# A change to a kernel

A Trainium2 kernel in raw Bass. Each change is traced through the code before it is run; then its result is given, and at the end why.

## The inputs

From the reference program:

~~~python
kernel_name = 'mk_adaln_d1_jaxref_r8_377d10'
_drawn_inputs = setup_inputs
def setup_inputs(seed: int=0):
    np.random.seed(seed)
    _w = jnp.asarray
    def _L0_attn_setup():
        import jax, jax.numpy as jnp
        import numpy as np
        B, T, C = (4, 512, 128)
        key = jax.random.key(seed)
        x = jax.random.normal(key, (B, T, C), dtype=jnp.float32)
        return {'x': x}
    _L0_attn_in = _L0_attn_setup()
    def _L0_ffn_setup():
        import jax, jax.numpy as jnp
        import numpy as np
        B, SEQ, D, E, F = (4, 128, 128, 8, 512)
        CAPACITY = 2
        key = jax.random.key(seed)
        ks = jax.random.split(key, 8)
        x = jax.random.normal(ks[0], (B, SEQ, D), jnp.float32)
        gate_weight = jax.random.normal(ks[1], (E, D), jnp.float32) * 0.006
        W1 = jax.random.normal(ks[2], (E, D, F), jnp.float32) * (1.0 / np.sqrt(D))
        b1 = jnp.zeros((E, F), jnp.float32)
        W2 = jax.random.normal(ks[3], (E, F, D), jnp.float32) * (1.0 / np.sqrt(F))
        b2 = jnp.zeros((E, D), jnp.float32)
        Ws1 = jax.random.normal(ks[4], (D, F), jnp.float32) * (1.0 / np.sqrt(D))
        bs1 = jnp.zeros((F,), jnp.float32)
        Ws2 = jax.random.normal(ks[5], (F, D), jnp.float32) * (1.0 / np.sqrt(F))
        bs2 = jnp.zeros((D,), jnp.float32)
        return {'x': x, 'gate_weight': gate_weight, 'W1': W1, 'b1': b1, 'W2': W2, 'b2': b2, 'Ws1': Ws1, 'bs1': bs1, 'Ws2': Ws2, 'bs2': bs2}
    _L0_ffn_in = _L0_ffn_setup()
    _L0_c = _w((lambda *s: np.random.randn(*s).astype(np.float32) * 0.05)(2, 128))
    _L0_wmod = _w((lambda *s: np.random.randn(*s).astype(np.float32) * 0.05)(128, 6 * 128) * 128 ** (-0.5))
    _d = {'L0_attn_x': _L0_attn_in['x'], 'L0_ffn_gate_weight': _L0_ffn_in['gate_weight'], 'L0_ffn_W1': _L0_ffn_in['W1'], 'L0_ffn_b1': _L0_ffn_in['b1'], 'L0_ffn_W2': _L0_ffn_in['W2'], 'L0_ffn_b2': _L0_ffn_in['b2'], 'L0_ffn_Ws1': _L0_ffn_in['Ws1'], 'L0_ffn_bs1': _L0_ffn_in['bs1'], 'L0_ffn_Ws2': _L0_ffn_in['Ws2'], 'L0_ffn_bs2': _L0_ffn_in['bs2'], 'L0_c': _L0_c, 'L0_wmod': _L0_wmod}
    _x0 = _d['L0_attn_x']
    _d['L0_attn_x'] = jax.random.normal(jax.random.fold_in(jax.random.key(seed), 1), (2, 2048, 128), dtype=_x0.dtype)
    del _x0
    return _d
def setup_inputs(seed=0):
    import zlib
    import numpy as np
    out = dict(_drawn_inputs(seed))
    spreads = {'L0_ffn_b1': (0.0, 2.0),
     'L0_ffn_b2': (0.0, 0.8),
     'L0_ffn_bs1': (0.0, 0.515),
     'L0_ffn_bs2': (0.0, 0.34)}
    factors = {}
    for name, (base, spread) in spreads.items():
        noise = np.random.default_rng([zlib.crc32(name.encode()), seed]).standard_normal(out[name].shape)
        drawn = base * np.exp(spread * noise) if base else spread * noise
        out[name] = jnp.asarray(drawn.astype(out[name].dtype))
    for name, factor in factors.items():
        out[name] = (out[name] * factor).astype(out[name].dtype)
    return out
~~~

## The kernel

This version passes the check below. Parts that the changes do not touch are left out, as marked.

~~~python
from contextlib import ExitStack
import numpy as np
import concourse.bass as bass
from concourse import mybir
ALU = mybir.AluOpType
ACT = mybir.ActivationFunctionType
F32 = mybir.dt.float32
I32 = mybir.dt.int32
U32 = mybir.dt.uint32
F16 = mybir.dt.float16
AX_X = mybir.AxisListType.X
P = 128
D = 128
F = 512
E = 8
NC = F // P
S = 4096
SEQ = 2048
BLK = 512
NB = S // BLK
NT = BLK // P
TOPK = 2 * S
EPS = 1e-5
RING = 6
NU = 2 * NB + E - 1
ROW = D + E + D
NPAD = BLK
XR = 10
AHEAD = 9
WR = 4
UMIN = TOPK // BLK
BITS = list(range(29, -1, -1))
LAG = 2
BIT0 = 2
BIT_AT = {BIT0 + i: i for i in range(len(BITS))}
H0 = max(BIT_AT) + 1
# ... lines 37 to 42 stand in the diff
TR = 5
CLOSE_AT = {21: 0, 23: 1, 25: 2, 27: 3, 29: 4, 31: 5, 33: 6, 35: 7}
PART0 = 5
PER_GAP = 2
ROWS_AT = {3: NB - 3, 5: NB - 2, 7: NB - 1}
def gathered(v):
    return min(max(NT * AHEAD + PER_GAP * (v + 1), NT * (v + 5)), NT * NU)
SEMS = """ld_cst ld_uc ld_rows ld_x0 ld_x1 ld_x2 ld_x3 ld_x4 ld_x5 ld_x6 ld_x7 ld_wmod ld_ws ld_inv
ld_wu0 ld_wu1 ld_wu2 ld_wu3 ld_xg0 ld_xg1 ld_xg2 ld_xg3 ld_xg4 ld_xg5 ld_xg6 ld_xg7 ld_xg8 ld_xg9
st_gb st_z st_ht0 st_ht1 st_sc st_out0 st_out1 st_sc0 st_sc1
# ... lines 53 to 59 stand in the diff
    return v + 2 if v or s >= NT // 2 else 1
def on_step(s):
    if 0 <= s < GS0:
        return s
    if UNIT1 <= s < UNIT1 + NC * NU:
        return s - UNIT1 + GS0
    return None
def adaln_moe(nc, x, gw, w1, b1, w2, b2, ws1, bs1, ws2, bs2, c_in, wmod, consts, ucon, icon, inv, out):
    rows_dram = nc.dram_tensor("rows_scratch", [S + NPAD, ROW], F32, kind="Internal").ap()
    with ExitStack() as ctx:
        def sb(name, shape, dt=F32):
            return ctx.enter_context(nc.sbuf_tensor(name, shape, dt))
        def ps(name):
            return ctx.enter_context(nc.psum_tensor(name, [P, BLK], F32))
        M = {n: ctx.enter_context(nc.semaphore("s_" + n)) for n in SEMS}
        CST = sb("CST", [P, 3 * P])
        IDENT, TRI, ONES = CST[:, 0:P], CST[:, P:2 * P], CST[:, 2 * P:3 * P]
        UC = sb("UC", [P, NU + E + NT * NU + NT])
        IC = sb("IC", [P, BLK + 2], F16)
        UIOTA, E8 = UC[:, 0:NU], UC[:, NU:NU + E]
        SIG = UC[:, NU + E:NU + E + NT * NU]
        PADR = UC[:, NU + E + NT * NU:NU + E + NT * NU + NT]
# ... lines 82 to 87 stand in the diff
        WMOD = sb("WMOD", [P, 6 * D])
        ROWS = sb("ROWS", [P, P])
        COL = sb("COL", [P, 55 + SEQ // P])
        B1, B2, GWC, INVT = COL[:, 0:36], COL[:, 36:45], COL[:, 47:55], COL[:, 55:55 + SEQ // P]
        DCA, DCB = sb("DCA", [P, 2, P]), sb("DCB", [P, 2, P])
        CBR = sb("CBR", [P, 2, P])
        XW = sb("XW", [P, NB * BLK])
        X = XW[:, :].rearrange("p (b t c) -> p b t c", b=NB, t=NT)
        WU = XW[:, :].rearrange("p (k s) -> p k s", k=WR)
        R1 = sb("R1", [P, XR * NT * ROW])
        XN = R1[:, 0:1024].rearrange("p (k t c) -> p k t c", k=2, t=NT)
        XN2 = R1[:, 1024:2048].rearrange("p (k t c) -> p k t c", k=2, t=NT)
        CT = R1[:, 2048:3072].rearrange("p (k s) -> p k s", k=2)
        XG = R1[:, :].rearrange("p (k t c) -> p k t c", k=XR, t=NT)
        X2 = sb("X2", [P, NB, BLK])
        H2F = sb("H2F", [P, S])
        HT = sb("HT", [P, 2, BLK])
        HF = sb("HF", [P, RING, BLK])
        TMP = sb("TMP", [P, TR, BLK])
        SHO = sb("SHO", [P, 2, BLK])
        XT = sb("XT", [P, 2, BLK])
        YE = sb("YE", [P, 2, BLK])
        YO = sb("YO", [P, 2, NT, P])
        GBC = sb("GBC", [P, 2, D])
        SM = sb("SM", [P, 48])
# ... lines 113 to 115 left out
        SGN = SM[:, 14:18].rearrange("p (h k) -> p h k", h=2)
        MX = SM[:, 18:22].rearrange("p (h k) -> p h k", h=2)
        GG = SM[:, 22:26].rearrange("p (h k) -> p h k", h=2)
        OP = SM[:, 26:30].rearrange("p (h k) -> p h k", h=2)
        CA, CB, GBS = SM[:, 30:32], SM[:, 32:34], SM[:, 34:36]
        NHALF = SM[:, 36:40]
        KR, EXPT = SM[:, 40:41], SM[:, 41:42]
        C1, SB2, GBV = OP[:, 1, :], MODv[:, 1, 0:2], GG[:, 1, :]
        ST = sb("ST", [P, 2, NB, NT, 6])
        MV = sb("MV", [P, 2, NB, NT, 2])
        VE = sb("VE", [P, 2, NB, NT])
        NM = sb("NM", [P, 2, NB, NT])
        RS = sb("RS", [P, 2, NB, 2, NT])
        PW = sb("PW", [P, NB, NT])
        RED = sb("RED", [P, 3, NB * NT])
        EX = sb("EX", [P, NB * NT * E])
        SCT = sb("SCT", [P, NB * NT * E])
        TK = sb("TK", [P, 5 * 256 + 2])
        SEL, GT, RK = (TK[:, i * 256:(i + 1) * 256] for i in range(3))
        EQ0, EQ = TK[:, 768:1024], TK[:, 769:1025]
# ... lines 136 to 146 stand in the diff
        EIDI = sb("EIDI", [P, NU], I32)
        USED = sb("USED", [P, 1], I32)
        UTI = sb("UTI", [P, 2, E], I32)
        IDXB = sb("IDXB", [P, NU, NT], U32)
        STC = sb("STC", [P, 2])
        DQ = sb("DQ", [P, 2, P + 1], F16)
        HM = sb("HM", [P, 2, 2, BLK], F16)
        CNB = sb("CNB", [P, 4, NT])
        GJ = sb("GJ", [P, P])
        CB1, CB2 = sb("CB1", [P, 2, NC]), sb("CB2", [P, 3, 1])
        GTM, GT4 = sb("GTM", [P, NT, E]), sb("GT4", [P, 2, NT])
        UB = [ps("U0"), ps("U1")]
        YB = [ps("Y0"), ps("Y1")]
        RB = [ps("R0"), ps("R1b"), ps("R2")]
        LG = ps("LG")
        TOKA = PART0 * NT
        def when(eng, v, used):
            return eng.If(used > v) if v >= UMIN else ExitStack()
        def down_weights(g):
            u, c = g // NC, g % NC
            w = WS if u < NB else WU[:, (u - NB) % WR, :]
            return w[:, F + c * P:F + (c + 1) * P]
        def sync(eng):
            def load_x(b):
                src = x[b * BLK:(b + 1) * BLK, :].rearrange("(t p) c -> p t c", p=P)
# ... lines 172 to 189 left out
            for q in range(NT):
                eng.dma_start(INV[:, q, :],
                              inv[0, q * BLK:(q + 1) * BLK].partition_broadcast(P)).then_inc(M["ld_inv"], 16)
# ... lines 193 to 205 left out
            for n in range(2):
                eng.dma_start(rows_dram[n * S // 2:(n + 1) * S // 2, D + E:ROW].rearrange("(t p) c -> p t c", p=P),
                              GBC[:, n, :].unsqueeze(1).to_broadcast([P, S // 2 // P, D])).then_inc(M["st_gb"], 16)
            for b in range(NB):
                eng.wait_ge(M["a_ht"], b + 1)
                eng.dma_start(rows_dram[b * BLK:(b + 1) * BLK, 0:D].rearrange("(t p) c -> p t c", p=P),
                              HT[:, b % 2, :].rearrange("p (t c) -> p t c", t=NT)).then_inc(M[f"st_ht{b % 2}"], 16)
            eng.wait_ge(M["v_sc"], 2)
            eng.dma_start(rows_dram[0:S, D:D + E].rearrange("(t p) e -> p t e", p=P),
                          SCT[:, :].rearrange("p (t e) -> p t e", e=E)).then_inc(M["st_sc"], 16)
            for s in range(NSTEP):
                if s in CLOSE_AT:
                    b = CLOSE_AT[s]
                    eng.wait_ge(M["v_out"], b + 1)
                    eng.dma_start(out[b * BLK:(b + 1) * BLK, :].rearrange("(t p) c -> p t c", p=P),
# ... lines 221 to 230 left out
        def scalar(eng):
# ... lines 232 to 238 left out
            eng.wait_ge(M["v_cols"], 1)
# ... lines 240 to 250 left out
            def ratio(q):
                eng.wait_ge(M["ld_inv"], 16 * NT)
                eng.activation(INV[:, q, :], INV[:, q, :], ACT.Identity, bias=ONES[:, 0:1],
# ... lines 254 to 262 left out
            def affine2(b):
                n = b // 4
                bank = RB[1] if b < NB - 1 else RB[2]
                eng.wait_ge(M["pe_t4"], b + 1)
                eng.wait_ge(M["v_mod"], 9)
                eng.activation(H2F[:, b * BLK:(b + 1) * BLK], bank[:, :], ACT.Identity, bias=SB2[:, n:n + 1],
                               scale=C1[:, n:n + 1]).then_inc(M["a_h2f"], 1)
            def rows_out(b):
# ... lines 271 to 273 left out
                eng.activation(HT[:, b % 2, :], RB[2][:, :], ACT.Copy).then_inc(M["a_ht"], 1)
            def expo(part):
                lo, hi = (0, TOKA * E) if part == 0 else (TOKA * E, NB * NT * E)
                eng.wait_ge(M["v_sub"], part + 1)
                eng.activation(EX[:, lo:hi], EX[:, lo:hi], ACT.Exp).then_inc(M["a_exp"], 1)
            norm1(0)
            for j in range(NB):
# ... lines 281 to 284 left out
                if j == 2:
                    eng.wait_ge(M["pe_gbc"], 1)
                    eng.activation(GBC[:, :, :].rearrange("p n c -> p (n c)"), RB[2][:, 0:2 * P],
# ... lines 288 to 295 left out
                if j == 0:
# ... lines 297 to 299 left out
                    eng.activation(CBR[:, :, :].rearrange("p n c -> p (n c)"), RB[1][:, 0:2 * P],
# ... lines 301 to 323 left out
            def copy_x(v):
                with when(eng, v, used):
# ... lines 326 to 328 left out
                    eng.activation(XT[:, v % 2, :], RB[0][:, :], ACT.Copy).then_inc(M["a_xh"], 1)
# ... lines 330 to 338 left out
            for s in range(NSTEP):
# ... lines 340 to 348 left out
                if s == (H0 + K_DQ) // 2:
                    eng.wait_ge(M["pe_dq"], 1)
                    eng.wait_ge(M["v_stc"], 1)
                    eng.activation(DQ[:, :, 0:P], RB[2][:, 0:256].rearrange("p (k q) -> p k q", k=2),
# ... lines 353 to 364 left out
        def vector(eng):
            seq = {"v_tk": 0, "v_st": 0, "v_ds": 0, "v_ix": 0}
            def step(name, ins):
                ins.then_inc(M[name], 1)
                seq[name] += 1
                return seq[name]
            def stats(k, b, src, done):
                for t in range(NT):
                    n = step("v_st", eng.bn_stats(ST[:, k, b, t, :], src[:, t, :]))
                eng.wait_ge(M["v_st"], n)
# ... lines 375 to 377 left out
            def stats1(b):
                eng.wait_ge(M[f"ld_x{b}"], 16)
                stats(0, b, X[:, b, :, :], "v_ag1")
            def stats2(b):
                eng.wait_ge(M["v_x2"], b + 1)
                stats(1, b, X2[:, b, :].rearrange("p (t c) -> p t c", t=NT), "v_ag2")
            def norm1(b):
                eng.wait_ge(M["g_rs1"], b + 1)
                eng.wait_ge(M["v_ag1"], b + 1)
# ... lines 387 to 389 left out
                eng.tensor_scalar(XN[:, b % 2, t, :], X[:, b, t, :], MV[:, 0, b, t, 0:1], RS[:, 0, b, 0, t:t + 1],
                                  ALU.subtract, ALU.mult).then_inc(M["v_xn"], 1)
            def norm2_last():
                b = NB - 1
                eng.wait_ge(M["v_ag2"], NB)
                eng.wait_ge(M["g_pw2"], NB)
                eng.wait_ge(M["pe_t4"], NB - 2)
                for t in range(NT):
                    m = eng.tensor_scalar(XN2[:, b % 2, t, :], X2[:, b, t * P:(t + 1) * P], MV[:, 1, b, t, 0:1],
                                          RS[:, 1, b, 0, t:t + 1], ALU.subtract, ALU.mult)
                m.then_inc(M["v_xn2"], 1)
            def keep_x2(b):
# ... lines 402 to 404 left out
                eng.tensor_tensor(X2[:, b, :].rearrange("p (t c) -> p t c", t=NT),
                                  YB[b % 2][:, :].rearrange("p (t c) -> p t c", t=NT),
                                  CBR[:, n, :].unsqueeze(1).to_broadcast([P, NT, P]), ALU.add).then_inc(M["v_x2"], 1)
            def prefix(b):
                init = 0.0 if b % 4 == 0 else CT[:, (b - 1) % 2, BLK - 1:BLK]
                eng.wait_ge(M["pe_t1"], b + 1)
                if b:
                    eng.wait_ge(M["v_ct"], b)
                if b % 4:
                    eng.wait_ge(M["a_rat"], b % 4)
                else:
                    eng.wait_ge(M["v_rat"], 1)
                if b >= 2:
                    eng.wait_ge(M["pe_t3"], b - 1)
                eng.tensor_tensor_scan(CT[:, b % 2, :], INV[:, b % 4, :], UB[b % 2][:, :], init, ALU.mult,
                                       ALU.add).then_inc(M["v_ct"], 1)
            def modulation():
                eng.wait_ge(M["pe_mod"], 1)
                eng.tensor_copy(MOD, UB[1][:, 0:12]).then_inc(M["v_mod"], 1)
                eng.wait_ge(M["v_mod"], 1)
                eng.tensor_scalar(SGN, MODv[:, :, 4:6], 0.0, 2.0, ALU.is_ge, ALU.mult).then_inc(M["v_mod"], 1)
                eng.wait_ge(M["v_mod"], 2)
                eng.tensor_scalar(SGN, SGN, 1.0, None, ALU.subtract).then_inc(M["v_mod"], 1)
                eng.wait_ge(M["v_mod"], 3)
                eng.tensor_tensor(MX, SGN, MODv[:, :, 4:6], ALU.mult).then_inc(M["v_mod"], 1)
                eng.tensor_scalar(OP, MODv[:, :, 2:4], 1.0, None, ALU.add).then_inc(M["v_mod"], 1)
                eng.wait_ge(M["v_mod"], 5)
                eng.scalar_tensor_tensor(GG, MX, 0.25, SGN, ALU.max, ALU.mult).then_inc(M["v_mod"], 1)
                eng.wait_ge(M["v_mod"], 6)
                eng.tensor_tensor(CA, GG[:, 0, :], OP[:, 0, :], ALU.mult).then_inc(M["v_mod"], 1)
                eng.tensor_tensor(CB, GG[:, 0, :], MODv[:, 0, 0:2], ALU.mult).then_inc(M["v_mod"], 1)
                eng.tensor_scalar(GBS, GG[:, 1, :], B2[:, 8:9], None, ALU.mult).then_inc(M["v_mod"], 1)
            def diagonals():
                eng.wait_ge(M["v_mod"], 9)
                eng.wait_ge(M["ld_cst"], 16)
                for n in range(2):
                    eng.tensor_scalar(DCA[:, n, :], IDENT, CA[:, n:n + 1], None, ALU.mult).then_inc(M["v_dg"], 1)
                    eng.tensor_scalar(DCB[:, n, :], IDENT, CB[:, n:n + 1], None, ALU.mult).then_inc(M["v_dg"], 1)
            def softmax(part, half):
                t0, t1 = (0, TOKA) if part == 0 else (TOKA, NB * NT)
                n = t1 - t0
                logits = LG[:, 0:n * E] if part == 0 else RB[0][:, 0:n * E]
# ... lines 447 to 450 left out
                if half == 0:
                    eng.wait_ge(M["pe_lg"], NB if part else PART0)
                    k = step("v_tk", eng.tensor_reduce(mx, logits, AX_X, ALU.max))
                    eng.wait_ge(M["v_tk"], k)
                    eng.tensor_tensor(ex, logits, mx.unsqueeze(2).to_broadcast([P, n, E]),
                                      ALU.subtract).then_inc(M["v_sub"], 1)
                    return
                eng.wait_ge(M["a_exp"], part + 1)
                k = step("v_tk", eng.tensor_reduce(sm, ex, AX_X, ALU.add))
                eng.wait_ge(M["v_tk"], k)
                k = step("v_tk", eng.reciprocal(rc, sm))
                eng.wait_ge(M["v_tk"], k)
                eng.tensor_tensor(sc, ex, rc.unsqueeze(2).to_broadcast([P, n, E]), ALU.mult).then_inc(M["v_sc"], 1)
            stats1(0)
            eng.wait_ge(M["pe_cols"], 1)
            eng.tensor_copy(COL[:, :], UB[0][:, 0:55 + SEQ // P]).then_inc(M["v_cols"], 1)
# ... lines 467 to 470 left out
            diagonals()
            eng.wait_ge(M["ld_inv"], 16 * NT)
            eng.tensor_scalar(INV[:, 0, :], INV[:, 0, :], -1.0, 1.0, ALU.mult, ALU.add).then_inc(M["v_rat"], 1)
            eng.wait_ge(M["v_rat"], 1)
            for j in range(NB):
                if j + 1 < NB:
                    norm1(j + 1)
                prefix(j)
                if j == 1:
                    for n in range(2):
                        eng.tensor_scalar(TMP[:, 0, n * P:(n + 1) * P], IDENT, GG[:, 1, n:n + 1], None,
                                          ALU.mult).then_inc(M["v_gbd"], 1)
                if j:
                    stats2(j - 1)
                if j + 3 < NB:
                    stats1(j + 3)
                keep_x2(j)
            stats2(NB - 1)
            softmax(0, 0)
            norm2_last()
# ... lines 491 to 496 stand in the diff
            softmax(1, 1)
            used = None
            def count(i):
                eng.wait_ge(M["v_cand"], i + 1)
                eng.tensor_scalar(GT, SCT[:, :], C_I.bitcast(F32), None, ALU.is_ge, ALU.add,
                                  accum_out=CNT[:, i % 2:i % 2 + 1]).then_inc(M["v_cnt"], 1)
            def bit(i):
                eng.wait_ge(M["pe_sum"], i + 1)
                eng.wait_ge(M["v_tk"], seq["v_tk"])
                n = step("v_tk", eng.tensor_scalar(M_I, LG[:, 256 + i % 2:257 + i % 2], float(TOPK),
                                                   float(1 << BITS[i]), ALU.is_ge, ALU.mult))
                eng.wait_ge(M["v_tk"], n)
                if BITS[i]:
                    eng.wait_ge(M["v_cnt"], i + 1)
                    eng.scalar_tensor_tensor(C_I, M_I, 1 << (BITS[i] - 1), T_I, ALU.bitwise_or,
                                             ALU.bitwise_or).then_inc(M["v_cand"], 1)
                    count(i + 1)
                step("v_tk", eng.tensor_tensor(T_I, T_I, M_I, ALU.bitwise_or))
            def close(b):
                eng.wait_ge(M["pe_out"], b + 1)
                eng.wait_ge(M["v_x2"], b + 1)
                if b >= 2:
                    eng.wait_ge(M[f"st_out{b % 2}"], 16 * (b // 2))
                eng.tensor_tensor(SHO[:, b % 2, :], RB[1][:, :], X2[:, b, :], ALU.add).then_inc(M["v_out"], 1)
            def ties(k):
                TF = T_I.bitcast(F32)
                ones = ONES[:, 0:1].to_broadcast([P, 256])
                if k == K_MASK:
# ... lines 525 to 550 stand in the diff
                    first = CX[:, 0:256].rearrange("p (e t) -> p e t", e=E)
# ... lines 552 to 572 stand in the diff
                                      OFF.unsqueeze(2).to_broadcast([P, E, NB * NT]), ALU.add).then_inc(M["v_dq"], 1)
                    eng.wait_ge(M["v_dq"], 1)
                    eng.tensor_tensor(EQ, GT, CUM, ALU.add).then_inc(M["v_dq"], 1)
                    eng.tensor_copy(USED[:, :], UE[:, E - 1:E]).then_inc(M["v_used"], 1)
                elif k == K_DQ:
                    eng.wait_ge(M["pe_stc"], 1)
                    eng.tensor_copy(STC[:, :], LG[:, 0:256].rearrange("p (k q) -> p k q",
                                                                      k=2)[:, :, 0]).then_inc(M["v_stc"], 1)
                    idx_mask(0)
                    eng.tensor_tensor(CMP[:, :, :], UE.unsqueeze(1).to_broadcast([P, NU, E]),
                                      UIOTA.unsqueeze(2).to_broadcast([P, NU, E]), ALU.is_le).then_inc(M["v_eid"], 1)
                    eng.wait_ge(M["v_eid"], 1)
                    eng.tensor_reduce(EIDF[:, :], CMP[:, :, :], AX_X, ALU.add).then_inc(M["v_eid"], 1)
                    eng.wait_ge(M["v_eid"], 2)
                    eng.tensor_scalar(EIDF[:, :], EIDF[:, :], float(E - 1), None, ALU.min).then_inc(M["v_eid"], 1)
                    eng.wait_ge(M["v_eid"], 3)
                    eng.tensor_copy(EIDI[:, :], EIDF[:, :]).then_inc(M["v_eid"], 1)
                elif k == K_IDX:
                    idx_count(0)
                    eng.tensor_tensor(OH[:, :, :], EIDF[:, :].unsqueeze(2).to_broadcast([P, NU, E]),
                                      E8.unsqueeze(1).to_broadcast([P, NU, E]), ALU.is_equal).then_inc(M["v_oh"], 1)
                if k in MASK_AT:
                    idx_mask(MASK_AT[k])
                elif k - 2 in MASK_AT:
                    idx_count(MASK_AT[k - 2])
            def idx_mask(v):
                with when(eng, v, used):
                    eng.wait_ge(M["v_stc"], 1)
                    if v >= 2:
# ... lines 602 to 607 stand in the diff
                    m.then_inc(M["v_hm"], 1)
            def idx_count(v):
                bank = RB[2]
                c0, c1, c2, c3 = (CNB[:, i, :] for i in range(4))
                tiles = bank[:, 0:(NT - 1) * (P + 1)].rearrange("p (s q) -> p s q", s=NT - 1)[:, :, P]
                with when(eng, v, used):
                    eng.wait_ge(M["pe_idx"], v + 1)
# ... lines 615 to 620 stand in the diff
                                eng.wait_ge(M["v_ix"], n)
                            at = bank[:, s * (P + 1):s * (P + 1) + P] if s < NT - 1 else LG[:, 0:P]
                            n = step("v_ix", eng.tensor_scalar(GJ[:, :], at, SIG[:, i:i + 1], None, ALU.is_le,
                                                               ALU.add, accum_out=c0[:, s:s + 1]))
# ... lines 625 to 642 stand in the diff
                with when(eng, v, used):
                    eng.wait_ge(M["v_eid"], 4)
                    if v >= 2:
                        eng.wait_ge(M["a_gelu"], NC * (NB + v - 2) + NC)
                    r = eng.value_load(EIDI[0:1, v:v + 1], min_val=0, max_val=E - 1)
                    a = B1[:, 0:E * NC].rearrange("p (e c) -> p e c", e=E)[:, bass.ds(r, 1), :]
                    eng.tensor_copy(CB1[:, k, :], a.rearrange("p a n -> p (a n)")).then_inc(M["v_cb1"], 1)
                    if v >= 3:
                        eng.wait_ge(M["a_ye"], v - 2)
                    eng.tensor_copy(CB2[:, v % 3, :], B2[:, bass.ds(r, 1)]).then_inc(M["v_cb2"], 1)
            def yo(v):
                k, r = v % 2, v % XR
                with when(eng, v, used):
                    eng.wait_ge(M[f"ld_xg{r}"], 64 * (v // XR + 1))
                    eng.wait_ge(M["v_oh"], 1)
                    if v:
                        eng.wait_ge(M["v_gt"], 2 * v)
                    eng.tensor_tensor(GTM[:, :, :], XG[:, r, :, D:D + E],
                                      OH[:, v, :].unsqueeze(1).to_broadcast([P, NT, E]),
                                      ALU.mult).then_inc(M["v_gt"], 1)
# ... lines 663 to 665 left out
                    eng.tensor_reduce(GT4[:, k, :], GTM[:, :, :], AX_X, ALU.add).then_inc(M["v_gt"], 1)
# ... lines 667 to 670 left out
                    for t in range(NT):
                        m = eng.scalar_tensor_tensor(YO[:, k, t, :], RB[1][:, t * P:(t + 1) * P], GT4[:, k, t:t + 1],
                                                     XG[:, r, t, D + E:ROW], ALU.mult, ALU.mult)
# ... lines 674 to 679 left out
            eng.wait_ge(M["v_sc"], 2)
# ... lines 681 to 702 left out
        def gpsimd(eng):
            eng.memset(NHALF, -0.5).then_inc(M["g_half"], 1)
            eng.memset(ON16[:, :], 1.0).then_inc(M["g_tr"], 1)
            eng.memset(ZERO[:, :], 0.0).then_inc(M["g_zero"], 1)
            used = None
            def rstd1(b):
                eng.wait_ge(M["v_ag1"], b + 1)
                eng.wait_ge(M["g_half"], 1)
                eng.tensor_scalar(VE[:, 0, b, :], MV[:, 0, b, :, 1], 1.0, EPS, ALU.mult, ALU.add).then_inc(M["g_ve1"], 1)
                eng.tensor_scalar(NM[:, 0, b, :], MV[:, 0, b, :, 0], -1.0, 0.0, ALU.mult, ALU.add).then_inc(M["g_nm1"], 1)
# ... lines 713 to 715 left out
                eng.wait_ge(M["v_cols"], 1)
                eng.tensor_tensor(RS[:, 0, b, 0, :], PW[:, b, :], INVT[:, NT * (b % 4):NT * (b % 4) + NT],
                                  ALU.mult).then_inc(M["g_sc1"], 1)
                eng.wait_ge(M["g_sc1"], b + 1)
                eng.wait_ge(M["g_nm1"], b + 1)
                eng.tensor_tensor(RS[:, 0, b, 1, :], NM[:, 0, b, :], RS[:, 0, b, 0, :], ALU.mult).then_inc(M["g_rs1"], 1)
            def rstd2(b):
                eng.wait_ge(M["v_ag2"], b + 1)
                eng.tensor_scalar(VE[:, 1, b, :], MV[:, 1, b, :, 1], 1.0, EPS, ALU.mult, ALU.add).then_inc(M["g_ve2"], 1)
                if b < NB - 1:
                    eng.tensor_scalar(NM[:, 1, b, :], MV[:, 1, b, :, 0], -1.0, 0.0, ALU.mult,
                                      ALU.add).then_inc(M["g_nm2"], 1)
                eng.wait_ge(M["g_ve2"], b + 1)
                eng.tensor_tensor(RS[:, 1, b, 0, :], VE[:, 1, b, :], NHALF, ALU.pow).then_inc(M["g_pw2"], 1)
                if b == NB - 1:
                    return
                eng.wait_ge(M["g_pw2"], b + 1)
                eng.wait_ge(M["g_nm2"], b + 1)
                eng.tensor_tensor(RS[:, 1, b, 1, :], NM[:, 1, b, :], RS[:, 1, b, 0, :], ALU.mult).then_inc(M["g_rs2"], 1)
            rstd1(0)
            rstd1(1)
            eng.wait_ge(M["ld_cst"], 16)
            eng.tensor_copy(TR16[:, :], TRI).then_inc(M["g_tr"], 1)
            eng.tensor_scalar(NEGI[:, :], IDENT, -1.0, 0.0, ALU.mult, ALU.add).then_inc(M["g_tr"], 1)
            rstd1(2)
            for j in range(NB):
                if j:
                    rstd2(j - 1)
                if j + 3 < NB:
                    rstd1(j + 3)
# ... lines 746 to 751 stand in the diff
                        eng.wait_ge(M["v_idx"], listed(v, s))
                    if s == 0:
                        if v >= XR:
                            eng.wait_ge(M["v_yo"], v - XR + 1)
                            eng.wait_ge(M["pe_xt"], v - XR + 1)
                        else:
                            eng.wait_ge(M["st_sc"], 16)
                            eng.wait_ge(M["st_ht0"], 16 * (NB // 2))
                            eng.wait_ge(M["st_ht1"], 16 * (NB // 2))
                            eng.wait_ge(M["st_gb"], 32)
                            eng.wait_ge(M["st_z"], 80)
                    eng.indirect_dma_start(
                        XG[:, v % XR, s, :], None, rows_dram,
                        bass.IndirectOffsetOnAxis(ap=IDXB[:, v, s:s + 1], axis=0)).then_inc(M[f"ld_xg{v % XR}"], 16)
            def scatter(v):
                with when(eng, v, used):
                    eng.wait_ge(M["v_yo"], v + 1)
                    if v:
                        eng.wait_ge(M[f"st_sc{(v - 1) % 2}"], 64 * ((v - 1) // 2 + 1))
                    else:
                        eng.wait_ge(M["st_out0"], 16 * (NB // 2))
                        eng.wait_ge(M["st_out1"], 16 * (NB // 2))
                    for s in range(NT):
                        eng.indirect_dma_start(
                            out, bass.IndirectOffsetOnAxis(ap=IDXB[:, v, s:s + 1], axis=0), YO[:, v % 2, s, :], None,
                            compute_op=ALU.add).then_inc(M[f"st_sc{v % 2}"], 16)
# ... lines 778 to 788 left out
        def tensor(eng):
            used = None
            def transposes(bank, src):
                for t in range(NT):
                    m = eng.transpose(bank[:, t * P:(t + 1) * P], src(t), IDENT)
# ... lines 794 to 797 left out
            eng.transpose(UB[0][:, 0:nr], ROWS[0:nr, :], IDENT[0:nr, 0:nr]).then_inc(M["pe_cols"], 1)
# ... lines 799 to 803 left out
            def turn_x(b):
                eng.wait_ge(M["a_xn"], b + 1)
                eng.wait_ge(M["v_xn"], b + 1)
                if b >= 2:
                    eng.wait_ge(M["v_ct"], b - 1)
                elif b == 1:
                    eng.wait_ge(M["v_mod"], 1)
                else:
                    eng.wait_ge(M["v_cols"], 1)
                transposes(UB[b % 2], lambda t: XN[:, b % 2, t, :]).then_inc(M["pe_t1"], 1)
            def add_x(b):
                if b >= 2:
                    eng.wait_ge(M["v_x2"], b - 1)
                eng.matmul(YB[b % 2][:, :], IDENT, X[:, b, :, :].rearrange("p t c -> p (t c)"), start=True, stop=False)
            def add_means(b):
                n = b // 4
                eng.wait_ge(M["v_dg"], 4)
                eng.wait_ge(M["v_ct"], b + 1)
# ... lines 822 to 825 left out
            def turn_xn2(b):
# ... lines 827 to 830 left out
                else:
                    eng.wait_ge(M["v_xn2"], 1)
                    eng.wait_ge(M["a_ht"], NB - 3)
                transposes(RB[1] if b < NB - 1 else RB[2], lambda t: XN2[:, b % 2, t, :]).then_inc(M["pe_t4"], 1)
            def logits(b):
                eng.wait_ge(M["a_h2f"], b + 1)
                for t in range(NT):
                    j = (b * NT + t) * E
                    o = LG[:, j:j + E] if b < PART0 else RB[0][:, j - TOKA * E:j - TOKA * E + E]
                    m = eng.matmul(o, H2F[:, b * BLK + t * P:b * BLK + (t + 1) * P], GWC, start=True, stop=True)
                m.then_inc(M["pe_lg"], 1)
            def turn_h2(b):
# ... lines 843 to 849 left out
                transposes(RB[2], lambda t: H2F[:, b * BLK + t * P:b * BLK + (t + 1) * P]).then_inc(M["pe_t6"], 1)
            turn_x(0)
            add_x(0)
            eng.wait_ge(M["v_dg"], 4)
            eng.matmul(RB[1][:, 0:2 * P], ONES, DCB[:, :, :].rearrange("p n c -> p (n c)"), start=True,
                       stop=True).then_inc(M["pe_cbr"], 1)
            for j in range(NB):
# ... lines 857 to 863 left out
                if j == 2:
                    eng.wait_ge(M["v_gbd"], 2)
                    eng.matmul(RB[2][:, 0:2 * P], ONES, TMP[:, 0, 0:2 * P], start=True,
# ... lines 867 to 871 left out
            def up(g):
                u, c = g // NC, g % NC
                bank = UB[g % 2]
                if g >= 2:
                    eng.wait_ge(M["a_gelu"], g - 1)
                else:
                    eng.wait_ge(M["v_ct"], NB)
                if u < NB:
                    eng.wait_ge(M["a_h2f"], u + 1)
                    eng.wait_ge(M["ld_ws"], 32)
                    eng.matmul(bank[:, :], WS[:, c * P:(c + 1) * P], H2F[:, u * BLK:(u + 1) * BLK], start=True,
# ... lines 883 to 887 left out
                eng.matmul(bank[:, :], WU[:, v % WR, c * P:(c + 1) * P], XT[:, v % 2, :], start=True,
# ... lines 889 to 895 left out
            def down(g):
                u, c = g // NC, g % NC
                bank = YB[u % 2]
# ... lines 899 to 903 left out
                if c == 0:
                    if u < 2:
                        eng.wait_ge(M["v_x2"], NB - 1 + u)
                    elif u - 2 < NB:
                        eng.wait_ge(M["a_sh"], u - 1)
                    else:
                        eng.wait_ge(M["a_ye"], u - 2 - NB + 1)
                eng.matmul(bank[:, :], down_weights(g), HF[:, g % RING, :], start=c == 0,
                           stop=c == NC - 1).then_inc(M["pe_dn"], 1)
            def bit(i):
                eng.wait_ge(M["v_cnt"], i + 1)
                eng.wait_ge(M["g_tr"], 2)
                eng.matmul(LG[:, 256 + i % 2:257 + i % 2], ON16[:, :], CNT[:, i % 2:i % 2 + 1], start=True,
                           stop=True).then_inc(M["pe_sum"], 1)
            def close(b):
                eng.wait_ge(M["a_sh"], b + 1)
                if b:
                    eng.wait_ge(M["v_out"], b)
                else:
                    eng.wait_ge(M["a_h2f"], NB)
# ... lines 924 to 941 stand in the diff
                    eng.wait_ge(M["v_dq"], 2)
                    eng.wait_ge(M["a_ht"], NB)
                    eng.wait_ge(M["g_tr"], 3)
                    for h in range(2):
                        o = RB[2][:, h * P:(h + 1) * P]
                        eng.matmul(o, EQ[:, h * P:(h + 1) * P], IDENT, start=True, stop=False)
                        m = eng.matmul(o, EQ0[:, h * P:(h + 1) * P], NEGI[:, :], start=False, stop=True)
                    m.then_inc(M["pe_dq"], 1)
                elif k == K_IDX:
                    idx_mm(0)
                elif k - 1 in MASK_AT:
                    idx_mm(MASK_AT[k - 1])
            def idx_mm(v):
                with when(eng, v, used):
                    eng.wait_ge(M["v_hm"], v + 1)
                    if v:
                        eng.wait_ge(M["v_gread"], 2 * v)
                    else:
                        eng.wait_ge(M["a_dq"], 1)
                        eng.wait_ge(M["v_stc"], 1)
                        eng.wait_ge(M["g_tr"], 4)
                    for s in range(NT):
                        o = RB[2][:, s * (P + 1):(s + 1) * (P + 1)] if s < NT - 1 else LG[:, 0:P + 1]
# ... lines 965 to 968 left out
            def xt(v):
                with when(eng, v, used):
# ... lines 971 to 975 left out
                    transposes(RB[0], lambda t: XG[:, v % XR, t, 0:D]).then_inc(M["pe_xt"], 1)
            def yt(v):
                with when(eng, v, used):
# ... lines 979 to 981 left out
                    else:
                        eng.wait_ge(M["v_out"], NB)
                    transposes(RB[1], lambda t: YE[:, v % 2, t * P:(t + 1) * P]).then_inc(M["pe_yt"], 1)
# ... lines 985 to 1028 left out
def kernel(**inputs):
# ... lines 1030 to 1047 left out
    icon = _np.zeros((P, BLK + 2), _np.float16)
    icon[:, 0:BLK] = _np.arange(BLK)
    step = _np.full(2 * P, P, _np.float16)
    step[::NB * NT] = -P * (NB * NT - 1)
    step[0] = 0
    icon[:, BLK:] = step.reshape(2, P).T
# ... lines 1054 to 1062 left out
~~~

## The check

Each version is built for the chip and then run in the instruction-level simulator with its race detector on. The run must end, and the outputs must be finite and agree with the reference within bounds. A version can fail by a data race, a semaphore race, a deadlock, NaN or inf, wrong values, a read of memory that it has not written, or a refusal by the build. The simulator fills memory that was never written with NaN and refuses most reads of bytes that still belong to an earlier tile.

## Change 1, to the kernel above

~~~diff
--- before.py
+++ after.py
@@ -37,6 +37,7 @@
 GS0 = NC * NB
 UNIT1 = GS0
 NSTEP = UNIT1 + NC * (NU + 3)
+FAR = 32768.0
 K_MASK, K_TIE, K_CUM, K_DQ, K_IDX = 0, 1, 2, 5, 6
 MASK_AT = {K_IDX - 2 + 4 * v: v for v in range(1, AHEAD)}
 LOAD_AT = {(H0 + K_IDX) // 2 + 1 + 3 * i: i for i in range(WR)}
@@ -53,7 +54,7 @@
 pe_cols pe_mod pe_gbc pe_cbr pe_t1 pe_t3 pe_t4 pe_t6 pe_lg pe_up pe_dn pe_out pe_sum pe_tie pe_cum pe_dq
 pe_idx pe_xt pe_yt pe_stc
 a_sil a_gbc a_rat a_cbr a_xn a_xn2 a_h2f a_ht a_exp a_gelu a_sh a_dq a_xh a_ye
-v_cols v_mod v_gbd v_dg v_st v_ag1 v_ag2 v_xn v_xn2 v_rat v_ct v_x2 v_sub v_sc v_tk v_cnt v_cand v_mask v_tie v_sel v_out
+v_cols v_mod v_gbd v_dg v_st v_ag1 v_ag2 v_xn v_xn2 v_rat v_ct v_x2 v_sub v_sc v_tk v_cnt v_cand v_mask v_kr v_tie v_sel v_out
 v_ds v_dq v_stc v_eid v_oh v_used v_hm v_idx v_ix v_gread v_cb1 v_cb2 v_gt v_yo v_zero
 g_tr g_half g_zero g_ve1 g_nm1 g_pw1 g_sc1 g_rs1 g_ve2 g_nm2 g_pw2 g_rs2""".split()
 def listed(v, s):
@@ -82,6 +83,7 @@
         IOTA, DT = IC[:, 0:BLK], IC[:, BLK:BLK + 2]
         TR16 = sb("TR16", [P, P], F16)
         ON16 = sb("ON16", [P, P], F16)
+        NON16, NTR16, NFAR = sb("NON16", [P, P], F16), sb("NTR16", [P, P], F16), sb("NFAR", [P, P], F16)
         ZERO = sb("ZERO", [P, BLK])
         INV = sb("INV", [P, NT, BLK])
         WS = sb("WS", [P, 2 * F])
@@ -136,11 +138,15 @@
         CX = TK[:, 1025:1282]
         NEGI = sb("NEGI", [P, P])
         CNT = sb("CNT", [P, 2], F16)
+        GEM, GTM16 = sb("GEM", [P, 256], F16), sb("GTM16", [P, 256], F16)
         TIE = sb("TIE", [P, 256], F16)
+        PADM = sb("PADM", [P, NT])
         TI = sb("TI", [P, 4], I32)
         T_I, C_I, M_I = TI[:, 0:1], TI[:, 1:2], TI[:, 2:3]
         EX8 = sb("EX8", [P, 4, E])
-        NE, UT, UE, OFF = (EX8[:, i, :] for i in range(4))
+        OFF = EX8[:, 0, :]
+        UEX = sb("UEX", [P, E + 1])
+        UE, UE0 = UEX[:, 1:E + 1], UEX[:, 0:E]
         CMP = sb("CMP", [P, NU, E])
         OH = sb("OH", [P, NU, E])
         EIDF = sb("EIDF", [P, NU])
@@ -491,6 +497,7 @@
             softmax(0, 1)
             eng.memset(EQ0[:, 0:1], 0.0).then_inc(M["v_zero"], 1)
             eng.memset(CX[:, 0:1], 0.0).then_inc(M["v_zero"], 1)
+            eng.memset(UEX[:, 0:1], 0.0).then_inc(M["v_zero"], 1)
             step("v_tk", eng.memset(T_I, 0))
             eng.memset(C_I, 1 << BITS[0]).then_inc(M["v_cand"], 1)
             softmax(1, 0)
@@ -525,26 +532,23 @@
                     eng.wait_ge(M["v_tk"], seq["v_tk"])
                     eng.wait_ge(M["v_cnt"], len(BITS))
                     by_expert = SCT[:, :].rearrange("p (t e) -> p e t", e=E)
-                    eng.tensor_scalar(TIE[:, :].rearrange("p (e t) -> p e t", e=E), by_expert, TF, None,
-                                      ALU.is_equal).then_inc(M["v_mask"], 1)
-                    eng.tensor_scalar(GT.rearrange("p (e t) -> p e t", e=E), by_expert, TF, None, ALU.is_gt, ALU.add,
-                                      accum_out=CNT[:, 0:1]).then_inc(M["v_mask"], 1)
+                    eng.tensor_scalar(GEM[:, :].rearrange("p (e t) -> p e t", e=E), by_expert, TF, None,
+                                      ALU.is_ge).then_inc(M["v_mask"], 1)
+                    eng.tensor_scalar(GTM16[:, :].rearrange("p (e t) -> p e t", e=E), by_expert, TF, None, ALU.is_gt,
+                                      ALU.add, accum_out=CNT[:, 0:1]).then_inc(M["v_mask"], 1)
                 elif k == K_TIE:
                     bank = RB[0]
-                    eng.wait_ge(M["pe_tie"], 1)
-                    eng.wait_ge(M["v_zero"], 2)
+                    eng.wait_ge(M["pe_tie"], 2)
+                    eng.wait_ge(M["v_zero"], 3)
                     eng.tensor_tensor_scan(CX[:, 1:257], ones, bank[:, 256:512], 0.0, ALU.mult,
                                            ALU.add).then_inc(M["v_tie"], 1)
-                    eng.wait_ge(M["pe_tie"], 2)
-                    n = step("v_tk", eng.tensor_scalar(KR, LG[:, 260:261], -1.0, float(TOPK), ALU.mult, ALU.add))
+                    eng.tensor_scalar(KR, LG[:, 260:261], -1.0, float(TOPK) - FAR, ALU.mult,
+                                      ALU.add).then_inc(M["v_kr"], 1)
                     eng.wait_ge(M["v_tie"], 1)
-                    eng.tensor_tensor(RK, CX[:, 0:256], bank[:, 0:256], ALU.add).then_inc(M["v_tie"], 1)
-                    eng.wait_ge(M["v_tie"], 2)
-                    eng.wait_ge(M["v_tk"], seq["v_tk"])
-                    n = step("v_tk", eng.scalar_tensor_tensor(SEL, RK, KR, TIE[:, :], ALU.is_le, ALU.mult))
-                    eng.wait_ge(M["v_tk"], n)
-                    eng.wait_ge(M["v_mask"], 2)
-                    eng.tensor_tensor(TIE[:, :], SEL, GT, ALU.add).then_inc(M["v_sel"], 1)
+                    eng.wait_ge(M["v_kr"], 1)
+                    eng.wait_ge(M["pe_tie"], 3)
+                    eng.scalar_tensor_tensor(TIE[:, :], RB[1][:, 0:256], KR, CX[:, 0:256], ALU.subtract,
+                                             ALU.is_le).then_inc(M["v_sel"], 1)
                 elif k == K_CUM:
                     bank = RB[0]
                     TOT, CUM = bank[:, 0:256], bank[:, 256:512]
@@ -552,21 +556,16 @@
                     eng.wait_ge(M["pe_cum"], 1)
                     n = step("v_ds", eng.tensor_tensor_scan(CX[:, 1:257], ones, TOT, 0.0, ALU.mult, ALU.add))
                     eng.wait_ge(M["v_ds"], n)
-                    n = step("v_ds", eng.tensor_tensor(NE, CX[:, 1:257].rearrange("p (e t) -> p e t", e=E)[:, :, NB * NT - 1],
-                                                       first[:, :, 0], ALU.subtract))
-                    eng.wait_ge(M["v_ds"], n)
-                    n = step("v_ds", eng.tensor_scalar(UTI[:, 0, :], NE, 1.0, float(BLK - 1), ALU.mult, ALU.add))
+                    last = CX[:, 1:257].rearrange("p (e t) -> p e t", e=E)[:, :, NB * NT - 1]
+                    n = step("v_ds", eng.scalar_tensor_tensor(UTI[:, 0, :], last, float(BLK - 1), first[:, :, 0],
+                                                              ALU.add, ALU.subtract))
                     eng.wait_ge(M["v_ds"], n)
                     n = step("v_ds", eng.tensor_scalar(UTI[:, 1, :], UTI[:, 0, :], 9, None, ALU.logical_shift_right))
                     eng.wait_ge(M["v_ds"], n)
-                    n = step("v_ds", eng.tensor_scalar(UT, UTI[:, 1, :], 1.0, None, ALU.max))
-                    eng.wait_ge(M["v_ds"], n)
-                    n = step("v_ds", eng.tensor_tensor_scan(UE, ONES[:, 0:1].to_broadcast([P, E]), UT, 0.0,
+                    n = step("v_ds", eng.tensor_tensor_scan(UE, ONES[:, 0:1].to_broadcast([P, E]), UTI[:, 1, :], 0.0,
                                                             ALU.mult, ALU.add))
                     eng.wait_ge(M["v_ds"], n)
-                    n = step("v_ds", eng.tensor_tensor(OFF, UE, UT, ALU.subtract))
-                    eng.wait_ge(M["v_ds"], n)
-                    n = step("v_ds", eng.scalar_tensor_tensor(OFF, OFF, float(BLK), first[:, :, 0],
+                    n = step("v_ds", eng.scalar_tensor_tensor(OFF, UE0, float(BLK), first[:, :, 0],
                                                               ALU.mult, ALU.subtract))
                     eng.wait_ge(M["v_ds"], n)
                     eng.tensor_tensor(GT.rearrange("p (e t) -> p e t", e=E), first,
@@ -602,6 +601,7 @@
                         eng.wait_ge(M["pe_idx"], v - 1)
                     else:
                         eng.wait_ge(M["ld_uc"], 32)
+                        eng.wait_ge(M["g_tr"], 8)
                     for ch in range(2):
                         m = eng.tensor_scalar(HM[:, v % 2, ch, :], IOTA, STC[:, ch:ch + 1], float(-BLK * v),
                                               ALU.subtract, ALU.is_ge)
@@ -615,6 +615,12 @@
                     for lo, hi in ((0, 2), (2, NT)) if v == 0 else ((0, NT),):
                         if v or lo:
                             eng.wait_ge(M["v_idx"], listed(v, lo) - 1)
+                        mid = min(hi, NT - 1)
+                        n = step("v_ix", eng.tensor_tensor(c2[:, lo:mid], PADM[:, lo:mid], tiles[:, lo:mid],
+                                                           ALU.subtract))
+                        if hi == NT:
+                            n = step("v_ix", eng.tensor_tensor(c2[:, mid:hi], PADM[:, mid:hi], LG[:, P:P + 1],
+                                                               ALU.subtract))
                         for s in range(lo, hi):
                             i = NT * v + s
                             if s > lo:
@@ -625,18 +631,16 @@
                         eng.wait_ge(M["v_ix"], n)
                         if hi < NT:
                             n = step("v_ix", eng.tensor_tensor(c1[:, lo:hi], c0[:, lo:hi], tiles[:, lo:hi], ALU.add))
-                            eng.wait_ge(M["v_ix"], n)
                         else:
-                            eng.tensor_tensor(c1[:, lo:NT - 1], c0[:, lo:NT - 1], tiles[:, lo:NT - 1],
+                            eng.tensor_tensor(c1[:, lo:mid], c0[:, lo:mid], tiles[:, lo:mid],
                                               ALU.add).then_inc(M["v_gread"], 1)
-                            eng.tensor_tensor(c1[:, NT - 1:NT], c0[:, NT - 1:NT], LG[:, P:P + 1],
+                            eng.tensor_tensor(c1[:, mid:hi], c0[:, mid:hi], LG[:, P:P + 1],
                                               ALU.add).then_inc(M["v_gread"], 1)
-                            eng.wait_ge(M["v_gread"], 2 * v + 2)
-                        n = step("v_ix", eng.tensor_tensor(c2[:, lo:hi], PADR[:, lo:hi], c1[:, lo:hi], ALU.subtract))
-                        eng.wait_ge(M["v_ix"], n)
                         n = step("v_ix", eng.scalar_tensor_tensor(c3[:, lo:hi], c0[:, lo:hi], float(P), c2[:, lo:hi],
                                                                   ALU.is_ge, ALU.mult))
                         eng.wait_ge(M["v_ix"], n)
+                        if hi == NT:
+                            eng.wait_ge(M["v_gread"], 2 * v + 2)
                         eng.tensor_tensor(IDXB[:, v, lo:hi], c1[:, lo:hi], c3[:, lo:hi], ALU.add).then_inc(M["v_idx"], 1)
             def biases(v):
                 k = v % 2
@@ -746,6 +750,10 @@
             rstd2(NB - 1)
             eng.wait_ge(M["ld_uc"], 32)
             eng.tensor_copy(DQ[:, :, P], DT).then_inc(M["g_tr"], 1)
+            eng.tensor_scalar(NON16[:, :], ON16[:, :], -1.0, 0.0, ALU.mult, ALU.add).then_inc(M["g_tr"], 1)
+            eng.tensor_scalar(NTR16[:, :], TRI, -1.0, 0.0, ALU.mult, ALU.add).then_inc(M["g_tr"], 1)
+            eng.tensor_scalar(NFAR[:, :], IDENT, -FAR, 0.0, ALU.mult, ALU.add).then_inc(M["g_tr"], 1)
+            eng.tensor_scalar(PADM[:, :], PADR, 1.0, -float(P), ALU.mult, ALU.add).then_inc(M["g_tr"], 1)
             def gather(v, s):
                 with when(eng, v, used):
                     if s == 0 or (v == 0 and s == NT // 2):
@@ -924,18 +932,24 @@
                 transposes(RB[1], lambda t: TMP[:, b % TR, t * P:(t + 1) * P]).then_inc(M["pe_out"], 1)
             def ties(k):
                 if k == K_MASK:
+                    tot, rank = RB[0][:, 256:512], RB[1][:, 0:256]
                     eng.wait_ge(M["v_mask"], 1)
-                    eng.matmul(RB[0][:, 256:512], ON16[:, :], TIE[:, :], start=True, stop=True)
-                    eng.matmul(RB[0][:, 0:256], TR16[:, :], TIE[:, :], start=True, stop=True).then_inc(M["pe_tie"], 1)
+                    eng.wait_ge(M["g_tr"], 8)
+                    eng.matmul(tot, NON16[:, :], GEM[:, :], start=True, stop=False)
                     eng.wait_ge(M["v_mask"], 2)
+                    eng.matmul(tot, ON16[:, :], GTM16[:, :], start=False, stop=True).then_inc(M["pe_tie"], 1)
                     eng.matmul(LG[:, 260:261], ON16[:, :], CNT[:, 0:1], start=True, stop=True).then_inc(M["pe_tie"], 1)
+                    eng.matmul(rank, TR16[:, :], GEM[:, :], start=True, stop=False)
+                    eng.matmul(rank, NFAR[:, :], GEM[:, :], start=False, stop=False)
+                    eng.matmul(rank, NTR16[:, :], GTM16[:, :], start=False, stop=False)
+                    eng.matmul(rank, NFAR[:, :], GTM16[:, :], start=False, stop=True).then_inc(M["pe_tie"], 1)
                 elif k == K_CUM:
                     eng.wait_ge(M["v_sel"], 1)
                     eng.matmul(RB[0][:, 0:256], ON16[:, :], TIE[:, :], start=True, stop=True)
                     eng.matmul(RB[0][:, 256:512], TR16[:, :], TIE[:, :], start=True, stop=True).then_inc(M["pe_cum"], 1)
                 elif k == K_DQ:
                     eng.wait_ge(M["v_dq"], 1)
-                    eng.wait_ge(M["v_tie"], 2)
+                    eng.wait_ge(M["v_kr"], 1)
                     for h in range(2):
                         m = eng.transpose(LG[:, h * P:(h + 1) * P], GT[:, h * P:(h + 1) * P], IDENT)
                     m.then_inc(M["pe_stc"], 1)
~~~

### Trace

1. The hunks, in order.
 - Constants: `FAR = 32768.0`; new semaphore `v_kr`.
 - Tiles: fp16 `NON16, NTR16, NFAR, GEM, GTM16`; fp32 `PADM`, `UEX`. `UE`/`UE0` become shifted views of `UEX`; `NE` and `UT` go.
 - Vector prologue: third `v_zero` memset, on `UEX[:, 0:1]`.
 - K_MASK (vector): `GEM` (>=) and `GTM16` (>) replace `TIE` and `GT`, with `CNT[:, 0:1]` as accumulator.
 - K_TIE (vector): scan of RB[0] 256:512, `KR` shifted by FAR, one fused compare of RB[1] against `CX` into `TIE`.
 - K_CUM: `NE`, the max with 1 and the `UT` steps are folded away.
 - `idx_mask`: wait `g_tr` 8. `idx_count`: `c2` is built early from `PADM`.
 - GpSimd: four more `g_tr` increments.
 - Tensor K_MASK: six matmuls into RB[0], LG and RB[1]; K_DQ waits `v_kr` instead of `v_tie` 2.

2. Space. The new tiles take 3*256 + 2*512 + 16 + 36 = 1844 bytes per partition. The printed tiles total about 176 KiB (R1 42240, XW, X2 and H2F 16384 each, HF 12288, TMP 10240, the rest small). That is well under the roughly 208 KiB usable, so space is no issue.

3. Does the new selection arithmetic equal the old? Old: a tie is selected when CX + R <= K with K = TOPK - #gt, and every gt is selected. New: `tot` = -(ge sum) + (gt sum) = -ties, so `CX` is minus the exclusive tie prefix, T. `rank` = R - FAR*(ge+gt), and `KR` = K - FAR. The test `(rank - KR) <= CX` becomes R + T <= K - FAR + FAR*(ge+gt).
 - Above: ge+gt = 2, bound K + 32768, always true.
 - Tie: the bound is K, the old rule.
 - Below: K - 32768 is negative (K <= 8192) while R + T >= 0, hence false.
 -32768 is a power of two inside fp16 range, and all sums are integers below 2^24. The masks agree.

4. Do the accumulation groups break each other? In RB[0], `tot` runs `start=True, stop=False`, then `start=False, stop=True`, with no other matmul into RB[0] between. LG's matmul is in another bank. `rank` is four consecutive matmuls in RB[1], only the first with start. The Trainium skill's PSUM page says a start clears the written bits of the whole bank on those quadrants; no other start lands inside either group. Both groups survive.

5. RB[1] is a new bank for this stage: who else holds it? `(H0 + K_DQ) // 2` = 18 shows two half-steps per step, and H0 = 32, so K_MASK falls at step 16. `close(0)` is at step 21. The earlier users are `turn_xn2` for b < 7, read by `affine2`, which raises `a_h2f`; tensor's `logits(b)` waits `a_h2f, b + 1`, and vector's masks come after `pe_lg` reached NB in `softmax(1, 0)`. The later writer `close(0)` follows tensor's own `wait_ge(M["v_sel"], 1)` in K_CUM, which follows the vector read of RB[1]. Both sides are ordered.

6. `pe_tie` counts: tot 1, LG 2, rank 3. Vector waits 2 before reading RB[0] and `LG[:, 260:261]`, while tensor may still write RB[1]: different banks. It then waits `pe_tie` 3 before RB[1]. `CX` is covered by `v_tie` 1, and `KR` by `v_kr` 1. The fused op has one PSUM tensor input, one SBUF tensor and an SBUF pointer scalar, which is legal.

7. Removed waits at K_TIE: `v_tk`, `v_mask` 2, `v_tie` 2. `SEL`, `RK` and the `GT` mask are no longer read there. `TIE` is no longer an input of the K_MASK matmuls, so overwriting it has no earlier tensor reader. K_DQ's transposes into LG need the `KR` read of LG finished; `v_kr` 1 gives that. K_CUM writes `CX` only after `pe_cum`, which follows `v_sel`. `GT`'s last writer was `count`, covered by `v_cnt` at `len(BITS)`.

8. K_CUM: (last + 511) - first equals NE + 511, then shift by 9. The scan reads int32 `UTI[:, 1, :]` beside fp32 `ONES`. Is that allowed? The removed max also read that int32 tile as a stream in fp32 arithmetic, and the Trainium skill's VectorE page says integer operands are converted, exact below 2^24. `UE0` needs column 0, memset under `v_zero` 3, which K_TIE waited. Dropping the minimum of one unit: sum of ceilings lies between 16 (UMIN) and 23 (NU), and the `UE <= u` count skips an empty expert.

9. `idx_count`, v = 0: lo, hi = 0, 2 gives mid = 2, one `c2` write. For 2, 4: mid = 3, `c2[:, 2:3]` from tiles and `c2[:, 3:4]` from LG. A middle v: 0:3 and 3:4. The old c2 = PADR - c0 - tiles mattered only where c0 >= P; c0 counts 128 elements, so c0 = P there and PADM - tiles is equal. `wait_ge(M["v_ix"], n)` after the count loop covers `c0` and `c2`. `c1` precedes `c3`: for hi < NT it is counted in `v_ix`, and for hi = NT the `v_gread` wait sits before `IDXB`. `c2`'s bank reads complete before `c1` starts, so `v_gread` still frees the banks for `idx_mm`.

10. `g_tr`: ON16 1, TR16 2, NEGI 3, DQ 4, NON16 5, NTR16 6, NFAR 7, PADM 8. Waits of 8 on tensor and vector see all of them; the four need only `ld_cst` and `ld_uc`, already waited, so there is no cycle. Does `NON16` read `ON16` with no `g_tr` 1 wait on GpSimd? The memset is the second GpSimd instruction. Later GpSimd self-waits such as `wait_ge(M["g_pw2"], b + 1)` are met by instructions far behind it, and each core handles its own 16 partitions from a strict FIFO. The memset is finished before the read; only a detector that ignores queue order would object.

11. Builder rules: the accumulator stays fp16 `CNT`, as `count` uses it; `GTM16` is only the elementwise 0/1 output. The new fp16 matmuls write fp32 PSUM.

12. Nothing found fails. The riskiest new access is the RB[1] rank, closed by `pe_tie` 3 before the read and `v_sel` 1 after it; the `ON16` self-read and the int32 scan operand are the leftover doubts. The forecast is that the version passes.

Verdict before the run: it passes the check (chance of passing: 77 in 100).

### Result

The version passed the check. It also gave the right result on a Trainium2 chip.

## Why change 1 passed

A near version failed with a data race:

~~~text
PsumBankConflict: PSUM bank conflict (core 0): DVE READ(R0) and the earlier PE WRITE(R0) both use PSUM bank 4, partitions 0-31, and nothing orders them: the earlier instruction is PE instruction #245 and engine DVE is only synchronized with PE instructions through #241.
Prior Instruction I-5259 :  PE Matmult out=[dt.float32@R0_set:[[512, 128], [1, 256]]] in=[dt.float16@GTM16_set:[[256, 128], [1, 256]], dt.float16@NFAR_set:[[128, 128], [1, 128]]] start_tensor_calc=False stop_tensor_calc=True tile_size=(128, 128) tile_position=(0, 0)  update:S[s_pe_tie]++1
[cut]
~~~

From that version to this one:

~~~diff
--- before.py
+++ after.py
@@ -548,5 +548,5 @@
                     eng.wait_ge(M["v_kr"], 1)
                     eng.wait_ge(M["pe_tie"], 3)
-                    eng.scalar_tensor_tensor(TIE[:, :], bank[:, 0:256], KR, CX[:, 0:256], ALU.subtract,
+                    eng.scalar_tensor_tensor(TIE[:, :], RB[1][:, 0:256], KR, CX[:, 0:256], ALU.subtract,
                                              ALU.is_le).then_inc(M["v_sel"], 1)
                 elif k == K_CUM:
@@ -933,5 +933,5 @@
             def ties(k):
                 if k == K_MASK:
-                    tot, rank = RB[0][:, 256:512], RB[0][:, 0:256]
+                    tot, rank = RB[0][:, 256:512], RB[1][:, 0:256]
                     eng.wait_ge(M["v_mask"], 1)
                     eng.wait_ge(M["g_tr"], 8)
@@ -950,5 +950,5 @@
                 elif k == K_DQ:
                     eng.wait_ge(M["v_dq"], 1)
-                    eng.wait_ge(M["v_tie"], 2)
+                    eng.wait_ge(M["v_kr"], 1)
                     for h in range(2):
                         m = eng.transpose(LG[:, h * P:(h + 1) * P], GT[:, h * P:(h + 1) * P], IDENT)
~~~

The weakest place is the overlap in K_TIE. Vector waits only for `pe_tie` 2 and then scans `bank[:, 256:512]` of `RB[0]`, while tensor may still be issuing the four rank matmuls that end with `pe_tie` 3. This version keeps them apart with `tot, rank = RB[0][:, 256:512], RB[1][:, 0:256]`: the scan reads one bank and the open writes go to another.

The near version put rank in `RB[0][:, 0:256]`: other columns, same bank. Its message names a DVE read of R0 against PE #245, the NFAR/GTM16 matmul that raises `pe_tie`, with DVE synchronized only through #241. Two tot matmuls, one LG matmul and four rank matmuls fit that: #241 is the LG one and #245 the last rank one. The reader is likely the scan, since the fused compare waits for `pe_tie` 3.

The rule comes from the message and the Trainium skill's PSUM page: bank and quadrant decide, not columns. `RB[1]` is itself free: `softmax(1, 0)` waits for `pe_lg` NB, whose `logits` wait for `a_h2f`.

The wait on `v_kr` replaces one on `v_tie` 2, which no printed line of this version raises; what that old wait would have done after the conflict is not run.

The trace in hindsight. The forecast was right, and step 6 decided it: "while tensor may still write RB[1]: different banks" is exactly what the near version lacked.

Step 1 is false in "six matmuls into RB[0], LG and RB[1]": two tot, one LG and four rank make seven.

Step 5 is false in "The earlier users are `turn_xn2` for b < 7": the `pe_cbr` matmul also writes `RB[1][:, 0:2 * P]`, and scalar copies it to `CBR`, both earlier. Its "`close(0)` is at step 21" rests on left-out lines; the printed `CLOSE_AT` use is sync's output store.

The pass settles both doubts of step 12: the detector accepted GpSimd's read of `ON16`, the build accepted the int32 scan operand, and the chip result was right.

To carry over. When a change lets one engine read PSUM after an early semaphore count while the matmuls behind a later count are still open, check that those matmuls write a different bank, not merely different columns.
